# A change to a kernel

A Trainium2 kernel in raw Bass. Each change is traced through the code before it is run; then its result is given, and at the end why.

## The inputs

From the reference program:

~~~python
kernel_name = 'mk_seq_preln_d1_jaxref_r8_30298d'
_drawn_inputs = setup_inputs
def setup_inputs(seed: int=0):
    np.random.seed(seed)
    _w = jnp.asarray
    def _L0_attn_setup():
        import jax, jax.numpy as jnp
        import numpy as np
        D_MODEL = 128
        N_HEADS = 16
        D_HEAD = D_MODEL // N_HEADS
        B, L = (2, 256)
        key = jax.random.key(seed)
        ks = jax.random.split(key, 9)
        s = 1.0 / np.sqrt(D_MODEL)
        inp = {'x': jax.random.normal(ks[0], (B, L, D_MODEL), dtype=jnp.float32)}
        for i, name in enumerate(['wq', 'wk', 'wv', 'wo']):
            inp[name + '_w'] = jax.random.normal(ks[1 + 2 * i], (D_MODEL, D_MODEL), dtype=jnp.float32) * s
            inp[name + '_b'] = jax.random.normal(ks[2 + 2 * i], (D_MODEL,), dtype=jnp.float32) * 0.01
        return inp
    _L0_attn_in = _L0_attn_setup()
    def _L0_ffn_setup():
        import jax, jax.numpy as jnp
        import numpy as np
        NUM_EXPERTS = 8
        TOP_K = 2
        key = jax.random.key(seed)
        ks = jax.random.split(key, 6)
        B, S, D, H, E = (4, 128, 128, 256, NUM_EXPERTS)
        x = jax.random.normal(ks[0], (B, S, D), dtype=jnp.float32)
        Wg = jax.random.normal(ks[1], (D, E), dtype=jnp.float32) * 0.02
        W1 = jax.random.normal(ks[2], (E, D, H), dtype=jnp.float32) * 0.02
        b1 = jax.random.normal(ks[3], (E, H), dtype=jnp.float32) * 0.02
        W2 = jax.random.normal(ks[4], (E, H, D), dtype=jnp.float32) * 0.02
        b2 = jax.random.normal(ks[5], (E, D), dtype=jnp.float32) * 0.02
        return {'x': x, 'Wg': Wg, 'W1': W1, 'b1': b1, 'W2': W2, 'b2': b2}
    _L0_ffn_in = _L0_ffn_setup()
    _d = {'L0_attn_x': _L0_attn_in['x'], 'L0_attn_wq_w': _L0_attn_in['wq_w'], 'L0_attn_wq_b': _L0_attn_in['wq_b'], 'L0_attn_wk_w': _L0_attn_in['wk_w'], 'L0_attn_wk_b': _L0_attn_in['wk_b'], 'L0_attn_wv_w': _L0_attn_in['wv_w'], 'L0_attn_wv_b': _L0_attn_in['wv_b'], 'L0_attn_wo_w': _L0_attn_in['wo_w'], 'L0_attn_wo_b': _L0_attn_in['wo_b'], 'L0_ffn_Wg': _L0_ffn_in['Wg'], 'L0_ffn_W1': _L0_ffn_in['W1'], 'L0_ffn_b1': _L0_ffn_in['b1'], 'L0_ffn_W2': _L0_ffn_in['W2'], 'L0_ffn_b2': _L0_ffn_in['b2']}
    _x0 = _d['L0_attn_x']
    _d['L0_attn_x'] = jax.random.normal(jax.random.fold_in(jax.random.key(seed), 1), (8, 512, 128), dtype=_x0.dtype)
    del _x0
    return _d
def setup_inputs(seed=0):
    import zlib
    import numpy as np
    out = dict(_drawn_inputs(seed))
    spreads = {}
    factors = {'L0_attn_wq_b': 5.877,
     'L0_attn_wk_b': 8.0,
     'L0_attn_wv_b': 8.0,
     'L0_attn_wo_b': 200.0,
     'L0_ffn_Wg': 21.42,
     'L0_ffn_W1': 24.238,
     'L0_ffn_b1': 178.831,
     'L0_ffn_W2': 8.0,
     'L0_ffn_b2': 200.0}
    for name, (base, spread) in spreads.items():
        noise = np.random.default_rng([zlib.crc32(name.encode()), seed]).standard_normal(out[name].shape)
        drawn = base * np.exp(spread * noise) if base else spread * noise
        out[name] = jnp.asarray(drawn.astype(out[name].dtype))
    for name, factor in factors.items():
        out[name] = (out[name] * factor).astype(out[name].dtype)
    return out
~~~

## The kernel

This version passes the check below. Parts that the changes do not touch are left out, as marked.

~~~python
from contextlib import ExitStack
import concourse.bass as bass
from concourse import mybir
ALU = mybir.AluOpType
ACT = mybir.ActivationFunctionType
AX_X = mybir.AxisListType.X
F32 = mybir.dt.float32
BF16 = mybir.dt.bfloat16
I32 = mybir.dt.int32
U32 = mybir.dt.uint32
P = 128
HEADS = 16
DH = P // HEADS
EPS = 1e-5
def wait(eng, sem, value, most=None):
    if isinstance(value, int):
        value = value if most is None else min(value, most)
        if value <= 0:
            return
    eng.wait_ge(sem, value)
# ... lines 21 to 23 left out
        for lag, stage in stages:
            if 0 <= s - lag < n_tiles:
                stage(s - lag)
def preln_linear_attention_moe(nc, x, w_qkv, b_qkv, w_o, b_o, w_gate, w1, b1, w2, b2, out):
    B, L, D = x.shape
    E, _, H = w1.shape
    T = L // P
    N = B * T
    TOKENS = N * P
    HC = H // P
    OUTER = D * DH
    K = 2
    ROW = D + 2
    REGION = TOKENS + P
    PAD_BLOCK = E * REGION
    NOWHERE = K * TOKENS
    G = 16
    W = 4
    READ = 8
    STATE_AFTER = 7
    BLOCKS = (K * TOKENS + E * (P - 1)) // P
    EARLY = 5
# ... lines 46 to 52 stand in the diff
    RING = 4
    OUTER_RING = 4
    QKV_RING = 3 * T
    AHEAD = [range(0, T), range(T, 2 * T), range(2 * T, N)]
    assert D == P and T == 4 and H == HC * P
    with ExitStack() as ctx:
        def sb(name, shape, dt=F32):
            return ctx.enter_context(nc.sbuf_tensor(name, shape, dt))
        def sem(name):
            return ctx.enter_context(nc.semaphore(name))
        dispatched = nc.dram_tensor("dispatched", [PAD_BLOCK + P, ROW], F32, kind="Internal").ap()
        returned = nc.dram_tensor("returned", [K * TOKENS, D], F32, kind="Internal").ap()
        ident = sb("ident", [P, P])
        causal = sb("causal", [P, P])
        earlier = sb("earlier", [P, P], BF16)
        ones = sb("ones", [P, P], BF16)
        headmask = sb("headmask", [P, P])
        expert_no = sb("expert_no", [P, E])
# ... lines 71 to 80 left out
        bias_parts = sb("bias_parts", [P, 4 * D], BF16)
        wo_sb = sb("wo_sb", [P, D])
        wg_sb = sb("wg_sb", [P, E])
# ... lines 84 to 91 left out
        eps = sb("eps", [P, 1])
        first_log = sb("first_log", [P, 1])
        log1 = sb("log1", [P, N])
        log2 = sb("log2", [P, N])
        stats = sb("stats", [P, N, 6])
        mv = sb("mv", [P, N, 2])
# ... lines 98 to 101 left out
        qT = sb("qT", [P, T, P])
        qkv = sb("qkv", [P, QKV_RING, 3 * D])
        outer = back[:, 0:OUTER_RING * OUTER].rearrange("p (r f) -> p r f", r=OUTER_RING)
        state = sb("state", [P, T, D])
        prod = back[:, OUTER_RING * OUTER:(OUTER_RING + 2) * OUTER].rearrange("p (r f) -> p r f", r=2)
        o_sb = sb("o_sb", [P, RING, D])
        oT = sb("oT", [P, RING, P])
# ... lines 109 to 111 left out
        norm2 = sb("norm2", [P, N, 2])
        rows = sb("rows", [P, N, K, ROW])
        xn2T = sb("xn2T", [P, RING, P])
        gmax = sb("gmax", [P, T])
        shifted = sb("shifted", [P, T, E])
# ... lines 117 to 150 left out
        ps = ctx.enter_context(nc.psum_tensor("ps", [P, 8, 512], F32))
        ps_run = [ps[:, 2:4, :], ps[:, 4:6, :]]
        ps_qkv = ps[:, 0, 0:3 * D]
        ps_lg = ps[:, 0, 3 * D:3 * D + T * E].rearrange("p (t e) -> p t e", t=T)
        ps_state = ps[:, 1, 0:D]
        ps_expert = ps[:, 1, D:D + E]
        ps_T1 = ps[:, 6, 0:P]
        ps_qT = ps[:, 6, P:2 * P]
        ps_oT = ps[:, 6, 2 * P:3 * P]
# ... lines 160 to 167 stand in the diff
        passed, fills, ident_done, masks_done, ids_done, consts = (
            sem("passed"), sem("fills"), sem("ident_done"), sem("masks_done"), sem("ids_done"), sem("consts"))
        x_in = [sem(f"x_in{b}") for b in range(B)]
        w_qkv_in, w_o_in, w_g_in, w_ffn = sem("w_qkv_in"), sem("w_o_in"), sem("w_g_in"), sem("w_ffn")
        bias_in, bias_step, bias_done = sem("bias_in"), sem("bias_step"), sem("bias_done")
        eps_done, first_done = sem("eps_done"), sem("first_done")
        stats_raw, stats_done, log1_done, rstd_done, norm_done = sem("stats_raw"), sem("stats_done"), sem("log1_done"), sem("rstd_done"), sem("norm_done")
        xn_done, T1_done, xnT_done = sem("xn_done"), sem("T1_done"), sem("xnT_done")
        qkv_mm, qkv_done, qT_mm, qT_done = sem("qkv_mm"), sem("qkv_done"), sem("qT_mm"), sem("qT_done")
        outer_pool, outer_dve, run_done, kv_done, state_done = sem("outer_pool"), sem("outer_dve"), sem("run_done"), sem("kv_done"), sem("state_done")
        prod_done, o_done, oT_mm, oT_done = sem("prod_done"), sem("o_done"), sem("oT_mm"), sem("oT_done")
# ... lines 179 to 184 stand in the diff
        chosen_done, pick_done, picked_done, before_done, place_mm = (
            sem("chosen_done"), sem("pick_done"), sem("picked_done"), sem("before_done"), sem("place_mm"))
        placeof_done, slot_done, dispatch_first, dispatch_rest = sem("placeof_done"), sem("slot_done"), sem("dispatch_first"), sem("dispatch_rest")
        cnt_mm, cnt_read, table_step, end_row_done, pads_done = sem("cnt_mm"), sem("cnt_read"), sem("table_step"), sem("end_row_done"), sem("pads_done")
        table_done = [sem("first_table_done"), sem("rest_table_done")]
        b2_in, b2_step, b2_done = sem("b2_in"), sem("b2_step"), sem("b2_done")
        xt_in = [sem(f"xt_in{t}") for t in range(G)]
        TX_done, xT_done, w1_done, h_mm, hT_done, y_mm, y_done = (
            sem("TX_done"), sem("xT_done"), sem("w1_done"), sem("h_mm"), sem("hT_done"), sem("y_mm"), sem("y_done"))
        return_done = [sem(f"return_done{t}") for t in range(G)]
        back_in = [sem(f"back_in{u}") for u in range(len(CLOSING))]
        first_added, both_added = sem("first_added"), sem("both_added")
        stored = sem("stored")
        def tile(g):
            return x_sb[:, g * P:(g + 1) * P]
        def states(g):
            return (T - 1) * (g // T) + g % T if g >= 0 else 0
# ... lines 202 to 205 left out
        def batches(g):
            return (g + 1) // T if g >= 0 else 0
# ... lines 208 to 223 left out
        def block_step(stages, k):
            for lag, stage in stages:
                if 0 <= k - lag < BLOCKS:
                    stage(k - lag)
# ... lines 228 to 232 left out
        def _(sp):
# ... lines 234 to 251 left out
            row_of = {}
# ... lines 253 to 280 left out
        def _(pool):
# ... lines 282 to 328 left out
            def b2_split(g):
# ... lines 330 to 339 left out
                elif g == 9:
# ... lines 341 to 346 left out
                    pool.tensor_tensor(b2_parts[64:65, :], b2_bc[64:65, :], b2_middle[64:65, :], ALU.subtract).then_inc(b2_done, 1)
                    pool.wait_ge(b2_done, 3)
            def send_back(n):
                wait(pool, y_done, n + 1)
                apart(pool)
                pool.indirect_dma_start(
# ... lines 353 to 370 stand in the diff
            act.wait_ge(bias_step, 1)
            for part in range(3):
# ... lines 373 to 376 left out
            act.activation(first_log[:, :], eps[:, :], ACT.Ln).then_inc(first_done, 1)
            def deviation1(n):
                own = AHEAD[n]
                act.wait_ge(stats_done, own.stop)
                act.activation(log1[:, own.start:own.stop], mv[:, own.start:own.stop, 1], ACT.Ln, bias=eps[:, 0:1]).then_inc(log1_done, 1)
# ... lines 382 to 386 left out
            def mean2_out(g):
                wait(act, x2_done, g + 1)
                act.activation(unread[:, 0, :], tile(g), ACT.Identity, scale=-1.0 / D,
                               accum_out=mean2[:, g:g + 1]).then_inc(mean2_done, 1)
            def spread2_out(g):
                wait(act, mean2_done, g + 1)
                act.activation(unread[:, 1, :], tile(g), ACT.Square, bias=mean2[:, g:g + 1],
                               accum_out=spread2[:, g:g + 1]).then_inc(spread2_done, 1)
            def variance_log2(g):
                wait(act, spread2_done, g + 1)
                act.activation(log2[:, g:g + 1], spread2[:, g:g + 1], ACT.Ln, bias=eps[:, 0:1], scale=1.0 / D).then_inc(log2_done, 1)
            def scale2_out(g):
                wait(act, log2_done, g + 1)
                act.activation(norm2[:, g, 0:1], log2[:, g:g + 1], ACT.Exp, scale=-0.5).then_inc(rstd2_done, 1)
            def shift2_out(g):
                wait(act, rstd2_done, g + 1)
                act.activation(norm2[:, g, 1:2], mean2[:, g:g + 1], ACT.Identity, scale=norm2[:, g, 0:1]).then_inc(norm2_done, 1)
            def chosen(g):
                if g % T < T - 1:
                    return
                b = g // T
                wait(act, ids_done, 1)
                wait(act, grec_done, b + 1)
                for u in range(T):
                    act.activation(rows[:, g + 1 - T + u, :, D + 1], top[:, u, 0:K], ACT.Identity,
                                   scale=grec[:, u:u + 1]).then_inc(chosen_done, 1)
            def normalize(g):
                wait(act, norm_done, 1 + (g >= AHEAD[1].start) + (g >= AHEAD[2].start))
                wait(act, T1_done, g + 1 - RING)
                act.activation(xn[:, g % RING, :], tile(g), ACT.Identity, bias=norm[:, g, 1:2],
                               scale=norm[:, g, 0:1]).then_inc(xn_done, 1)
# ... lines 418 to 421 left out
            def qkv_out(g):
                old = g - QKV_RING
# ... lines 424 to 426 left out
                wait(act, prod_done, old + 1)
                wait(act, kv_done, states(old - old % T + T - 1))
                act.activation(qkv[:, g % QKV_RING, :], ps_qkv, ACT.Identity).then_inc(qkv_done, 1)
            def exponentials(g):
                if g % T < T - 1:
                    return
                wait(act, shift_done, batches(g))
# ... lines 434 to 441 stand in the diff
            def qT_out(g):
                if g % T == 0:
# ... lines 444 to 450 stand in the diff
                act.activation(oT[:, g % RING, :], ps_oT, ACT.Identity).then_inc(oT_done, 1)
# ... lines 452 to 458 stand in the diff
                    part, at = numbers(b1_at, n)
                    act.wait_ge(table_done[part], 3)
                    bias_at.update(enumerate(read(mybir.EngineType.Activation, at, (E - 1) * HC), n))
            def xT_out(n):
                wait(act, TX_done, n + 1)
                wait(act, h_mm, n + 1 - W)
                act.activation(xT[:, n % W, :], ps_x, ACT.Identity).then_inc(xT_done, 1)
            def hT_out(n):
# ... lines 467 to 470 left out
                for c in range(HC):
                    act.activation(hT[:, n % W, c, :], ps_h[n % 2][:, c * P:(c + 1) * P], ACT.Relu,
                                   bias=b1_col[:, bass.ds(bias_at[n] + c, 1)]).then_inc(hT_done, 1)
            block_stages = [(1, xT_out), (3, hT_out), (-3, bias_registers)]
            tile_stages = [(10, mean2_out), (12, exponentials), (10, spread2_out), (0, qkv_out), (10, variance_log2), (11, xn2T_out), (10, scale2_out),
# ... lines 476 to 491 stand in the diff
                act.dma_start(out_t[g // T][:, g % T:g % T + tiles, :],
                              x_sb[:, g * D:(g + tiles) * D].rearrange("p (t d) -> p t d", t=tiles)).then_inc(stored, 16)
        @block.vector
        def _(dve):
            dve.memset(bias_bc[:, :], 0.0).then_inc(bias_step, 1)
            dve.memset(eps[:, :], EPS).then_inc(eps_done, 1)
            dve.memset(ident[:, :], 0.0).then_inc(fills, 1)
# ... lines 499 to 506 left out
            def mean1_out(b):
                own = range(b * T, (b + 1) * T)
                dve.wait_ge(x_in[b], 16)
                for g in own:
                    dve.bn_stats(stats[:, g, :], tile(g)).then_inc(stats_raw, 1)
                for g in own:
                    dve.wait_ge(stats_raw, g + 1)
                    dve.bn_aggr(mv[:, g, :], stats[:, g, :]).then_inc(stats_done, 1)
            def scale1_out(n):
                own = AHEAD[n]
                dve.wait_ge(rstd_done, n + 1)
                dve.scalar_tensor_tensor(out=norm[:, own.start:own.stop, 1], in0=mv[:, own.start:own.stop, 0], scalar=-1.0,
                                         in1=norm[:, own.start:own.stop, 0], op0=ALU.mult, op1=ALU.mult).then_inc(norm_done, 1)
            def scales_ahead(g):
                if g == 0:
# ... lines 522 to 528 stand in the diff
                wait(dve, qkv_done, g + 1)
                wait(dve, run_done, g + 1 - OUTER_RING)
                k = heads(qkv[:, g % QKV_RING, D:2 * D]).unsqueeze(2).to_broadcast([P, HEADS, DH, DH])
                v = heads(qkv[:, g % QKV_RING, 2 * D:3 * D]).unsqueeze(3).to_broadcast([P, HEADS, DH, DH])
                dve.tensor_tensor(outer[:, g % OUTER_RING, :].rearrange("p (h b a) -> p h b a", h=HEADS, b=DH), k, v,
                                  ALU.mult).then_inc(outer_dve, 1)
            def attend(g):
                wait(dve, run_done, g + 1)
                wait(dve, qkv_done, g + 1)
                wait(dve, o_done, g - 1)
                q = heads(qkv[:, g % QKV_RING, 0:D]).unsqueeze(2).to_broadcast([P, HEADS, DH, DH])
                run = ps_run[g % 2].rearrange("p u f -> p (u f)").rearrange("p (h b a) -> p h b a", h=HEADS, b=DH)
                dve.tensor_tensor(prod[:, g % 2, :].rearrange("p (h b a) -> p h b a", h=HEADS, b=DH), run, q,
                                  ALU.mult).then_inc(prod_done, 1)
            def state_out(g):
                if g % T == 0:
                    return
                wait(dve, kv_done, states(g))
                wait(dve, oT_mm, g + 1 - T)
                dve.tensor_tensor(state[:, g % T, :], ps_state, headmask[:, :], ALU.mult).then_inc(state_done, 1)
            def attend_sum(g):
                wait(dve, prod_done, g + 1)
                wait(dve, oT_mm, g + 1 - RING)
                dve.tensor_reduce(o_sb[:, g % RING, :], prod[:, g % 2, :].rearrange("p (f a) -> p f a", a=DH),
# ... lines 553 to 565 stand in the diff
                b = g // T
                wait(dve, exp_done, b + 1)
                wait(dve, chosen_done, T * b)
                for u in range(T):
                    dve.max(top[:, u, :], expd[:, u, :]).then_inc(top_done, 1)
                dve.tensor_reduce(gsum[:, :], expd[:, :, :], AX_X, ALU.add).then_inc(gsum_done, 1)
                for u in range(T):
                    wait(dve, top_done, T * b + u + 1)
                    apart(dve)
# ... lines 575 to 584 stand in the diff
                wait(dve, pick_done, b + 1)
                with nc.allow_low_precision("zero or one is exact in bfloat16"):
                    dve.tensor_reduce(picked[:, b, 0:T, :], pick[:, :, :, :].rearrange("p t k e -> p t e k"),
                                      AX_X, ALU.add).then_inc(picked_done, 1)
                wait(dve, picked_done, b + 1)
                wait(dve, before_done, b + 1)
                with nc.allow_low_precision("whole numbers up to 64 are exact in bfloat16"):
                    dve.tensor_reduce(picked[:, b + 1, T, :], picked[:, b, :, :].rearrange("p t e -> p e t"),
                                      AX_X, ALU.add).then_inc(before_done, 1)
            def places(g):
                if g % T < T - 1:
                    return
                b = g // T
                wait(dve, place_mm, b + 1)
                dve.tensor_tensor(place_of[:, :, :, :], pick[:, :, :, :], ps_place.unsqueeze(2).to_broadcast([P, T, K, E]),
                                  ALU.mult).then_inc(placeof_done, 1)
                wait(dve, placeof_done, b + 1)
                with nc.allow_low_precision("a single term of each sum is not zero"):
                    dve.tensor_reduce(slot[:, b * T * K:(b + 1) * T * K].rearrange("p (t k) -> p t k", t=T), place_of[:, :, :, :],
                                      AX_X, ALU.add).then_inc(slot_done, 1)
# ... lines 605 to 636 left out
            def count_first():
                dve.wait_ge(cnt_mm, 1)
                dve.tensor_copy(cnt_i[:, 0:E], ps_cnt).then_inc(cnt_read, 1)
            def first_table():
                dve.wait_ge(consts, N_CONSTS)
                dve.wait_ge(cnt_read, 1)
                step(dve.tensor_scalar(cnt_i[:, 0:E], cnt_i[:, 0:E], P.bit_length() - 1, None, ALU.arith_shift_right))
                step(dve.tensor_copy(n_full[:, :], cnt_i[:, 0:E]))
                step(dve.tensor_tensor_scan(end_full[:, :], one_row[:, 0:E], n_full[:, :], 0.0, ALU.mult, ALU.add))
                step(dve.tensor_scalar(jump[0][:, :], n_full[:, :], -float(P), float(REGION), ALU.mult, ALU.add))
                step(dve.tensor_tensor(past[0], block_no[:, 0:FIRST].unsqueeze(2).to_broadcast([1, FIRST, E]),
                                       end_full[:, :].unsqueeze(1).to_broadcast([1, FIRST, E]), ALU.is_ge))
                step(dve.tensor_reduce(expert_f[0][:, :], past[0], AX_X, ALU.add))
                experts_of(0)
                rows_from(0, FIRST, E)
                step(dve.tensor_tensor(row_f[0][:, :], row_f[0][:, :], block_row[:, 0:FIRST], ALU.add))
                dve.tensor_scalar(row_at[0][:, :], row_f[0][:, :], float(PAD_BLOCK), None, ALU.min).then_inc(table_done[0], 1)
            def left_by_first():
                step(dve.memset(end_first[:, 0:1], 0.0))
                step(dve.tensor_scalar(end_first[:, 1:E + 1], end_full[:, :], float(FIRST), None, ALU.min))
                step(dve.tensor_tensor(taken[:, 0:E], end_first[:, 1:E + 1], end_first[:, 0:E], ALU.subtract))
                step(dve.memset(expert_step[:, :], 1.0))
# ... lines 659 to 665 stand in the diff
                step(dve.tensor_scalar(cnt_i[:, :], cnt_i[:, :], P.bit_length() - 1, None, ALU.arith_shift_right))
# ... lines 667 to 678 stand in the diff
                step(dve.scalar_tensor_tensor(out=jump[1][:, :], in0=n_rest[:, :], scalar=-float(P), in1=jump[1][:, :],
                                              op0=ALU.mult, op1=ALU.add))
                rows_from(1, REST, QE)
                step(dve.scalar_tensor_tensor(out=row_f[1][:, :], in0=row_f[1][:, :], scalar=start_row[:, 0:1], in1=block_row[:, 0:REST],
                                              op0=ALU.add, op1=ALU.add))
                dve.tensor_scalar(row_at[1][:, :], row_f[1][:, :], float(PAD_BLOCK), None, ALU.min).then_inc(table_done[1], 1)
# ... lines 685 to 695 left out
            def y_weighted(n):
                wait(dve, y_mm, n + 1)
                wait(dve, return_done[n % G], 16 * (n // G))
                dve.tensor_scalar(y_sb[:, n % G, :], ps_y, xt[:, n % G, D + 1:D + 2], None, ALU.mult).then_inc(y_done, 1)
# ... lines 700 to 726 stand in the diff
                dve.wait_ge(back_in[u], 16)
                dve.tensor_tensor(x2_u, x2_u, y_u[:, :, 0, :], ALU.add).then_inc(first_added, 1)
                dve.wait_ge(first_added, u + 1)
                dve.tensor_tensor(x2_u, x2_u, y_u[:, :, 1, :], ALU.add).then_inc(both_added, 1)
        @block.tensor
        def _(pe):
            def transpose1(g):
                wait(pe, xn_done, g + 1)
                wait(pe, xnT_done, g)
                wait(pe, oT_done, g - 8)
                pe.transpose(ps_T1, xn[:, g % RING, :], ident[:, :]).then_inc(T1_done, 1)
# ... lines 738 to 752 left out
            def sum_state(g):
                if g % T == 0:
                    return
                u = g - 1
                if g == 1:
                    pe.wait_ge(expert_done, 1)
                wait(pe, qkv_done, g)
                wait(pe, state_done, states(g) - 1)
                pe.matmul(ps_state, qkv[:, u % QKV_RING, D:2 * D], qkv[:, u % QKV_RING, 2 * D:3 * D],
                          start=(u % T == 0), stop=True, skip_group_check=True).then_inc(kv_done, 1)
            def running_sums(g):
# ... lines 764 to 767 left out
                for u in range(2):
                    mm = pe.matmul(ps_run[g % 2][:, u, :], causal[:, :], outer[:, g % OUTER_RING, 512 * u:512 * (u + 1)],
                                   start=True, stop=True)
                mm.then_inc(run_done, 1)
            def o_transposed(g):
                wait(pe, o_done, g + 1)
                wait(pe, oT_done, g)
                wait(pe, qT_done, states(min(g + 1, N - 1)))
                wait(pe, xn2T_done, g - 3)
                mm = pe.matmul(ps_oT, o_sb[:, g % RING, :], ident[:, :], start=True, stop=(g % T == 0))
                if g % T:
                    wait(pe, state_done, states(g))
                    mm = pe.matmul(ps_oT, state[:, g % T, :], qT[:, g % T, :], start=False, stop=True)
                mm.then_inc(oT_mm, 1)
# ... lines 782 to 789 stand in the diff
                pe.matmul(ps_att, ones[:, :], bias_parts[:, 3 * D:4 * D], start=False, stop=True).then_inc(att_mm, 1)
            def transpose2(g):
                wait(pe, rows_done, g + 1)
                wait(pe, oT_done, g + 4, N)
                wait(pe, xn2T_done, g)
                pe.transpose(ps_T2, rows[:, g, 0, 0:D], ident[:, :]).then_inc(T2_done, 1)
            def gate(g):
                wait(pe, xn2T_done, g + 1)
                wait(pe, qkv_done, g + 12, N)
                wait(pe, shift_done, batches(g - 1))
                if g == 0:
                    pe.wait_ge(w_g_in, 16)
                pe.matmul(ps_lg[:, g % T, :], xn2T[:, g % RING, :], wg_sb[:, :], start=True, stop=True).then_inc(lg_mm, 1)
            def rank(g):
                if g % T < T - 1:
                    return
                b = g // T
                if b == 0:
# ... lines 808 to 814 stand in the diff
                    pe.matmul(ps_place[:, u + 1:T, :], ones[:, :],
                              picked[:, b, u, :].unsqueeze(1).to_broadcast([P, T - 1 - u, E]),
                              start=False, stop=False, skip_group_check=True)
                pe.matmul(ps_place, ones[:, :], picked[:, b, T, :].unsqueeze(1).to_broadcast([P, T, E]),
                          start=False, stop=False, skip_group_check=True)
                pe.matmul(ps_place, ones[:, :], region_h[:, :].unsqueeze(1).to_broadcast([P, T, E]),
                          start=False, stop=True, skip_group_check=True).then_inc(place_mm, 1)
            pe.wait_ge(ident_done, 1)
# ... lines 823 to 833 stand in the diff
                if n % READ == 0:
                    part, at = numbers(w2_at, n)
                    pe.wait_ge(table_done[part], 3)
                    w2_from.update(enumerate(read(mybir.EngineType.PE, at, (E - 1) * D), n))
            def transpose_x(n):
                if n == 0:
                    pe.wait_ge(prod_done, N)
                pe.wait_ge(xt_in[n % G], 16 * (n // G + 1))
                wait(pe, xT_done, n)
                pe.transpose(ps_x, xt[:, n % G, 0:D], ident[:, :]).then_inc(TX_done, 1)
            def hidden(n):
# ... lines 845 to 847 left out
                for c in range(HC):
                    mm = pe.matmul(ps_h[n % 2][:, c * P:(c + 1) * P], w1_of[:, n % W, c * P:(c + 1) * P], xT[:, n % W, :],
                                   start=True, stop=True)
                mm.then_inc(h_mm, 1)
            def output(n):
# ... lines 853 to 858 left out
                    pe.matmul(ps_y, hT[:, n % W, c, :], w2_sb[:, c, bass.ds(w2_from[n], D)], start=(c == 0), stop=False)
                pe.matmul(ps_y, ones[:, :], b2_parts[:, bass.ds(w2_from[n], D)], start=False, stop=True).then_inc(y_mm, 1)
# ... lines 861 to 883 stand in the diff
           L0_attn_wo_w, L0_attn_wo_b, L0_ffn_Wg, L0_ffn_W1, L0_ffn_b1, L0_ffn_W2, L0_ffn_b2):
    import numpy as np
# ... lines 886 to 907 left out
~~~

## The check

Each version is built for the chip and then run in the instruction-level simulator with its race detector on. The run must end, and the outputs must be finite and agree with the reference within bounds. A version can fail by a data race, a semaphore race, a deadlock, NaN or inf, wrong values, a read of memory that it has not written, or a refusal by the build. The simulator fills memory that was never written with NaN and refuses most reads of bytes that still belong to an earlier tile.

## Change 1, to the kernel above

~~~diff
--- before.py
+++ after.py
@@ -46,7 +46,6 @@
     FIRST = (K * EARLY * L - E * (P - 1)) // P
     FIRST -= FIRST % READ
     REST = BLOCKS - FIRST
-    STEPS = 2
     GROUPS = (B - 2, B - 1, B)
     QE = len(GROUPS) * E
     CLOSING = [(b * T, T) for b in range(B - 1)] + [((B - 1) * T + u, T // 2) for u in range(0, T, T // 2)]
@@ -160,8 +159,12 @@
         ps_T2 = ps[:, 6, 3 * P:4 * P]
         ps_att = ps[:, 7, 0:P]
         ps_place = ps[:, 7, P:P + T * E].rearrange("p (t e) -> p t e", t=T)
-        ps_cnt = ps[0:1, 7, P + T * E:P + T * E + E]
-        ps_cnts = ps[0:1, 7, P + T * E:P + T * E + QE]
+        ps_cnt = ps[0:1, 1, D + E:D + 2 * E]
+        ps_cnts = ps[0:1, 1, D + E:D + E + QE]
+        ps_qT_last = [ps[:, 0, 0:P], ps[:, 0, P:2 * P]]
+        ps_att_last = [ps[:, 7, 0:P], ps[:, 5, 0:P], ps[:, 4, 0:P], ps[:, 5, 0:P]]
+        ps_T2_last = [ps[:, 2, 0:P], ps[:, 3, 0:P]]
+        ps_lg_last = ps[:, 1, 2 * D:2 * D + T * E].rearrange("p (t e) -> p t e", t=T)
         ps_x = ps[:, 2, 0:P]
         ps_h = [ps[:, 3 + u, 0:H] for u in range(2)]
         ps_y = ps[:, 5, 0:D]
@@ -179,6 +182,8 @@
         att_mm, x2_done = sem("att_mm"), sem("x2_done")
         mean2_done, spread2_done, log2_done, rstd2_done, norm2_done = (
             sem("mean2_done"), sem("spread2_done"), sem("log2_done"), sem("rstd2_done"), sem("norm2_done"))
+        last_raw, last_stats, last_log, last_rstd, last_norm = (
+            sem("last_raw"), sem("last_stats"), sem("last_log"), sem("last_rstd"), sem("last_norm"))
         rows_done, T2_done, xn2T_done, lg_mm = sem("rows_done"), sem("T2_done"), sem("xn2T_done"), sem("lg_mm")
         gmax_done, shift_done, exp_done, gsum_done = sem("gmax_done"), sem("shift_done"), sem("exp_done"), sem("gsum_done")
         expert_done, grec_done, top_done, topi_done = sem("expert_done"), sem("grec_done"), sem("top_done"), sem("topi_done")
@@ -353,18 +358,13 @@
                     out=returned[:, :], out_offset=bass.IndirectOffsetOnAxis(ap=xt[:, n % G, D:D + 1].bitcast(I32), axis=0),
                     in_=y_sb[:, n % G, :], in_offset=None,
                     bounds_check=K * TOKENS - 1, oob_is_err=False).then_inc(return_done[n % G], 16)
-            sent = 0
             for s in range(N + 16):
                 if s >= 16:
                     dispatch(s - 16)
                 if s < N:
                     outer_product(s)
                     b2_split(s)
-                more = 2 if s == T * (EARLY + 1) + 15 else 1 if s >= T * (EARLY + 1) + 16 else 0
-                for _ in range(more):
-                    send_back(sent)
-                    sent += 1
-            for n in range(sent, BLOCKS):
+            for n in range(BLOCKS):
                 send_back(n)
         @block.scalar
         def _(act):
@@ -434,8 +434,16 @@
                 wait(act, topi_done, g + 1 - T)
                 wait(act, gsum_done, batches(g) - 1)
                 act.activation(expd[:, :, :], shifted[:, :, :], ACT.Exp).then_inc(exp_done, 1)
+            def last_deviation():
+                act.wait_ge(last_stats, T)
+                act.activation(log2[:, N - T:N], mv[:, N - T:N, 1], ACT.Ln, bias=eps[:, 0:1]).then_inc(last_log, 1)
+                act.wait_ge(last_log, 1)
+                act.activation(norm2[:, N - T:N, 0], log2[:, N - T:N], ACT.Exp, scale=-0.5).then_inc(last_rstd, 1)
             def rows_out(g):
-                wait(act, norm2_done, g + 1)
+                if g < N - T:
+                    wait(act, norm2_done, g + 1)
+                else:
+                    act.wait_ge(last_norm, 1)
                 wait(act, x2_done, g + 1)
                 act.activation(rows[:, g, :, 0:D], tile(g).unsqueeze(1).to_broadcast([P, K, D]), ACT.Identity,
                                bias=norm2[:, g, 1:2], scale=norm2[:, g, 0:1]).then_inc(rows_done, 1)
@@ -444,7 +452,7 @@
                     return
                 wait(act, qT_mm, states(g))
                 wait(act, oT_mm, g + 1 - T)
-                act.activation(qT[:, g % T, :], ps_qT, ACT.Identity).then_inc(qT_done, 1)
+                act.activation(qT[:, g % T, :], ps_qT if g < N - 2 else ps_qT_last[g + 2 - N], ACT.Identity).then_inc(qT_done, 1)
             def oT_out(g):
                 wait(act, oT_mm, g + 1)
                 wait(act, att_mm, g + 1 - RING)
@@ -452,7 +460,7 @@
             def xn2T_out(g):
                 wait(act, T2_done, g + 1)
                 wait(act, lg_mm, g + 1 - RING)
-                act.activation(xn2T[:, g % RING, :], ps_T2, ACT.Identity).then_inc(xn2T_done, 1)
+                act.activation(xn2T[:, g % RING, :], ps_T2 if g < N - 7 else ps_T2_last[g % 2], ACT.Identity).then_inc(xn2T_done, 1)
             bias_at = {}
             def bias_registers(n):
                 if n % READ == 0:
@@ -476,16 +484,47 @@
                            (-1, xnT_out), (10, shift2_out), (6, qT_out), (10, rows_out), (-2, normalize), (7, oT_out), (13, chosen),
                            (-2, deviations_ahead)]
             deviation1(0)
-            k = -3
-            for s in range(-2, N + 13):
+            for s in range(-2, N + 3):
                 for lag, stage in tile_stages:
                     if 0 <= s - lag < N:
                         stage(s - lag)
-                if s >= N + 4:
-                    for _ in range(STEPS):
-                        block_step(block_stages, k)
-                        k += 1
-            for k in range(k, BLOCKS + 3):
+            def row_of(g):
+                mean2_out(g)
+                spread2_out(g)
+                variance_log2(g)
+                scale2_out(g)
+                shift2_out(g)
+                rows_out(g)
+            qT_out(N - 3)
+            exponentials(N - 2 * T - 1)
+            oT_out(N - 4)
+            qT_out(N - 2)
+            row_of(N - 7)
+            qT_out(N - 1)
+            oT_out(N - 3)
+            xn2T_out(N - 8)
+            chosen(N - 2 * T - 1)
+            row_of(N - 6)
+            oT_out(N - 2)
+            row_of(N - 5)
+            oT_out(N - 1)
+            xn2T_out(N - 7)
+            xn2T_out(N - 6)
+            xn2T_out(N - 5)
+            last_deviation()
+            exponentials(N - T - 1)
+            rows_out(N - 4)
+            rows_out(N - 3)
+            xn2T_out(N - 4)
+            rows_out(N - 2)
+            xn2T_out(N - 3)
+            rows_out(N - 1)
+            chosen(N - T - 1)
+            xn2T_out(N - 2)
+            xn2T_out(N - 1)
+            exponentials(N - 1)
+            chosen(N - 1)
+            for k in range(-3, BLOCKS + 3):
                 block_step(block_stages, k)
             for u, (g, tiles) in enumerate(CLOSING):
                 act.wait_ge(both_added, u + 1)
@@ -522,7 +561,7 @@
                     scale1_out(2)
             def add_residual(g):
                 wait(dve, att_mm, g + 1)
-                dve.tensor_tensor(tile(g), ps_att, tile(g), ALU.add).then_inc(x2_done, 1)
+                dve.tensor_tensor(tile(g), ps_att if g < N - T else ps_att_last[g + T - N], tile(g), ALU.add).then_inc(x2_done, 1)
             def outer_product(g):
                 if g % 2 == 0:
                     return
@@ -553,13 +592,23 @@
                                   AX_X, ALU.add).then_inc(o_done, 1)
             def over_e(ap):
                 return ap[:, :].unsqueeze(2).to_broadcast([P, T, E])
+            def last_statistics(g):
+                dve.wait_ge(x2_done, g + 1)
+                dve.bn_stats(stats[:, g, :], tile(g)).then_inc(last_raw, 1)
+                dve.wait_ge(last_raw, g + 1 - (N - T))
+                dve.bn_aggr(mv[:, g, :], stats[:, g, :]).then_inc(last_stats, 1)
+            def last_shift():
+                dve.wait_ge(last_rstd, 1)
+                dve.scalar_tensor_tensor(out=norm2[:, N - T:N, 1], in0=mv[:, N - T:N, 0], scalar=-1.0, in1=norm2[:, N - T:N, 0],
+                                         op0=ALU.mult, op1=ALU.mult).then_inc(last_norm, 1)
             def softmax_start(g):
                 if g % T < T - 1:
                     return
+                logits = ps_lg if g < N - 1 else ps_lg_last
                 wait(dve, lg_mm, g + 1)
-                dve.tensor_reduce(gmax[:, :], ps_lg, AX_X, ALU.max).then_inc(gmax_done, 1)
+                dve.tensor_reduce(gmax[:, :], logits, AX_X, ALU.max).then_inc(gmax_done, 1)
                 wait(dve, gmax_done, batches(g))
-                dve.tensor_tensor(shifted[:, :, :], ps_lg, over_e(gmax), ALU.subtract).then_inc(shift_done, 1)
+                dve.tensor_tensor(shifted[:, :, :], logits, over_e(gmax), ALU.subtract).then_inc(shift_done, 1)
             def softmax_end(g):
                 if g % T < T - 1:
                     return
@@ -575,10 +624,11 @@
                     dve.max_index(top_i[:, u, :], top[:, u, :], expd[:, u, :]).then_inc(topi_done, 1)
                 wait(dve, topi_done, g + 1)
                 wait(dve, expert_done, 1)
-                if g + STATE_AFTER < N:
+                if g + STATE_AFTER < N - 2:
                     wait(dve, kv_done, states(g + STATE_AFTER))
+                numbers_e = ps_expert if g + STATE_AFTER < N - 2 else expert_no[:, :]
                 dve.tensor_tensor(pick[:, :, :, :], top_i[:, :, 0:K].unsqueeze(3).to_broadcast([P, T, K, E]),
-                                  ps_expert.unsqueeze(1).unsqueeze(1).to_broadcast([P, T, K, E]),
+                                  numbers_e.unsqueeze(1).unsqueeze(1).to_broadcast([P, T, K, E]),
                                   ALU.is_equal).then_inc(pick_done, 1)
                 wait(dve, gsum_done, b + 1)
                 dve.reciprocal(grec[:, :], gsum[:, :]).then_inc(grec_done, 1)
@@ -659,7 +709,7 @@
                 for q in range(1, len(GROUPS)):
                     step(dve.memset(expert_step[:, q * E - 1:q * E], float(1 - E)))
                 step(dve.memset(start_row[:, QE:QE + 1], float(PAD_BLOCK)))
-            def rest_table():
+            def rest_ends():
                 dve.wait_ge(cnt_mm, 2)
                 dve.tensor_tensor(end_row[:, :], ps_cnts[:, QE - E:QE], region_of[0:1, 0:E], ALU.add).then_inc(end_row_done, 1)
                 step(dve.tensor_scalar(cnt_i[:, :], ps_cnts, float(P - 1), None, ALU.add))
@@ -667,12 +717,14 @@
                 step(dve.tensor_copy(taken[:, E:QE + E], cnt_i[:, :]))
                 step(dve.tensor_tensor(n_rest[:, :], taken[:, E:QE + E], taken[:, 0:QE], ALU.subtract))
                 step(dve.tensor_tensor_scan(end_rest[:, :], one_row[:, :], n_rest[:, :], 0.0, ALU.mult, ALU.add))
+            def rest_experts():
                 with nc.allow_low_precision("zero or one is exact in bfloat16"):
                     step(dve.tensor_tensor(past[1], block_no[:, 0:REST].unsqueeze(2).to_broadcast([1, REST, QE]),
                                            end_rest[:, :].unsqueeze(1).to_broadcast([1, REST, QE]), ALU.is_ge))
                 step(dve.tensor_tensor(skipped[1], past[1], expert_step[:, :].unsqueeze(1).to_broadcast([1, REST, QE]), ALU.mult))
                 step(dve.tensor_reduce(expert_f[1][:, :], skipped[1], AX_X, ALU.add))
                 experts_of(1)
+            def rest_rows():
                 step(dve.scalar_tensor_tensor(out=start_row[:, 0:QE], in0=taken[:, 0:QE], scalar=float(P), in1=region_of[:, :],
                                               op0=ALU.mult, op1=ALU.add))
                 step(dve.tensor_tensor(jump[1][:, :], start_row[:, 1:QE + 1], start_row[:, 0:QE], ALU.subtract))
@@ -700,27 +752,37 @@
             block_stages = [(5, y_weighted), (0, w1_out), (-3, registers)]
             tile_stages = [(5, add_residual), (9, softmax_end), (1, attend_sum), (8, softmax_start), (0, attend), (0, scales_ahead),
                            (9, places), (2, state_out), (-2, outer_product)]
-            k = -3
-            for s in range(-2, N + 9):
+            for s in range(-2, N):
                 for lag, stage in tile_stages:
                     if 0 <= s - lag < N:
                         stage(s - lag)
-                    if s == N and stage is add_residual:
-                        count_first()
-                if s == N:
-                    first_table()
-                elif s == N + 3:
-                    left_by_first()
-                if s > N:
-                    for _ in range(STEPS):
-                        block_step(block_stages, k)
-                        k += 1
-            for _ in range(2 * STEPS):
+            count_first()
+            state_out(N - 2)
+            add_residual(N - 5)
+            softmax_end(N - 2 * T - 1)
+            attend_sum(N - 1)
+            state_out(N - 1)
+            places(N - 2 * T - 1)
+            for g in range(N - T, N):
+                add_residual(g)
+                last_statistics(g)
+            last_shift()
+            softmax_start(N - T - 1)
+            softmax_end(N - T - 1)
+            places(N - T - 1)
+            first_table()
+            left_by_first()
+            softmax_start(N - 1)
+            softmax_end(N - 1)
+            places(N - 1)
+            for k in range(-3, BLOCKS + 5):
                 block_step(block_stages, k)
-                k += 1
-            rest_table()
-            for k in range(k, BLOCKS + 5):
-                block_step(block_stages, k)
+                if k == 6:
+                    rest_ends()
+                elif k == 9:
+                    rest_experts()
+                elif k == 12:
+                    rest_rows()
             for u, (g, tiles) in enumerate(CLOSING):
                 x2_u = x_sb[:, g * D:(g + tiles) * D].rearrange("p (t d) -> p t d", t=tiles)
                 y_u = back[:, g * K * D:(g + tiles) * K * D].rearrange("p (t k d) -> p t k d", t=tiles, k=K)
@@ -782,8 +844,6 @@
             def project_out(g):
                 wait(pe, oT_done, g + 1)
                 wait(pe, x2_done, g)
-                if g == N - T:
-                    pe.wait_ge(cnt_read, 1)
                 if g == 0:
                     pe.wait_ge(w_o_in, 16)
                 pe.matmul(ps_att, oT[:, g % RING, :], wo_sb[:, :], start=True, stop=False)
@@ -808,7 +868,7 @@
                     pe.wait_ge(consts, 4)
                 wait(pe, picked_done, b + 1)
                 wait(pe, before_done, b + 1)
-                wait(pe, x2_done, g + 5, N)
+                wait(pe, x2_done, g + 5, N - T + 1)
                 wait(pe, placeof_done, b)
                 pe.matmul(ps_place, earlier[:, :], picked[:, b, 0:T, :], start=True, stop=False, skip_group_check=True)
                 for u in range(T - 1):
@@ -823,11 +883,10 @@
             pe.wait_ge(w_qkv_in, 16)
             def count_first():
                 pe.wait_ge(before_done, EARLY + 1)
-                pe.wait_ge(placeof_done, EARLY)
+                pe.wait_ge(state_done, states(N - 3) - 1)
                 pe.matmul(ps_cnt, ones[:, 0:1], picked[:, EARLY, T, :], start=True, stop=True).then_inc(cnt_mm, 1)
             def count_groups():
                 pe.wait_ge(before_done, B + 1)
-                pe.wait_ge(placeof_done, B)
                 pe.matmul(ps_cnts, ones[:, 0:1], picked[:, GROUPS[0]:B + 1, T, :], start=True, stop=True).then_inc(cnt_mm, 1)
             w2_from = {}
             def registers(n):
@@ -861,23 +920,88 @@
             block_stages = [(2, hidden), (0, transpose_x), (4, output), (-3, registers)]
             tile_stages = [(3, running_sums), (11, gate), (5, q_transposed), (7, o_transposed), (5, sum_state), (-1, project),
                            (-2, transpose1), (10, transpose2), (7, project_out), (12, rank)]
-            k = -3
-            for s in range(-2, N + 12):
-                if s == N + 3:
-                    pe.wait_ge(x2_done, N - T)
-                    count_first()
+            for s in range(-2, N + 3):
                 for lag, stage in tile_stages:
+                    if s == N + 2 and stage is sum_state:
+                        count_first()
                     if 0 <= s - lag < N:
                         stage(s - lag)
-                if s >= N + 4:
-                    for _ in range(STEPS):
-                        block_step(block_stages, k)
-                        k += 1
-            for _ in range(STEPS):
-                block_step(block_stages, k)
-                k += 1
+            def last_q_transposed(g):
+                wait(pe, qkv_done, N)
+                wait(pe, shift_done, batches(N - 2 * T - 1))
+                pe.transpose(ps_qT_last[g + 2 - N], qkv[:, g % QKV_RING, 0:D], ident[:, :]).then_inc(qT_mm, 1)
+            def last_state(g):
+                wait(pe, cnt_read, 1)
+                sum_state(g)
+            def last_o_transposed(g):
+                wait(pe, o_done, g + 1)
+                wait(pe, oT_done, g)
+                wait(pe, qT_done, states(N - 3))
+                wait(pe, xn2T_done, N - 7)
+                mm = pe.matmul(ps_oT, o_sb[:, g % RING, :], ident[:, :], start=True, stop=(g % T == 0))
+                if g % T:
+                    wait(pe, qT_done, states(g))
+                    wait(pe, state_done, states(g))
+                    mm = pe.matmul(ps_oT, state[:, g % T, :], qT[:, g % T, :], start=False, stop=True)
+                mm.then_inc(oT_mm, 1)
+            def last_project_out(g):
+                wait(pe, oT_done, g + 1)
+                if g == N - T:
+                    wait(pe, x2_done, N - T)
+                else:
+                    wait(pe, prod_done, N)
+                if g == N - 1:
+                    wait(pe, x2_done, N - 2)
+                att = ps_att_last[g + T - N]
+                pe.matmul(att, oT[:, g % RING, :], wo_sb[:, :], start=True, stop=False)
+                pe.matmul(att, ones[:, :], bias_parts[:, 3 * D:4 * D], start=False, stop=True).then_inc(att_mm, 1)
+            def last_transpose2(g):
+                wait(pe, rows_done, g + 1)
+                wait(pe, prod_done, N - 1)
+                if g >= N - 5:
+                    wait(pe, xn2T_done, g - 1)
+                pe.transpose(ps_T2_last[g % 2], rows[:, g, 0, 0:D], ident[:, :]).then_inc(T2_done, 1)
+            def last_gate(g):
+                wait(pe, xn2T_done, g + 1)
+                if g < N - T:
+                    wait(pe, qT_done, states(N - 1))
+                    wait(pe, shift_done, batches(N - 2 * T - 1))
+                else:
+                    wait(pe, state_done, states(N - 1))
+                logits = ps_lg if g < N - T else ps_lg_last
+                pe.matmul(logits[:, g % T, :], xn2T[:, g % RING, :], wg_sb[:, :], start=True, stop=True).then_inc(lg_mm, 1)
+            last_q_transposed(N - 2)
+            last_q_transposed(N - 1)
+            last_o_transposed(N - 4)
+            last_state(N - 2)
+            last_project_out(N - 4)
+            last_o_transposed(N - 3)
+            last_state(N - 1)
+            last_project_out(N - 3)
+            last_transpose2(N - 7)
+            last_gate(N - 8)
+            last_o_transposed(N - 2)
+            rank(N - 2 * T - 1)
+            last_project_out(N - 2)
+            last_transpose2(N - 6)
+            last_o_transposed(N - 1)
+            last_project_out(N - 1)
+            last_transpose2(N - 5)
+            last_gate(N - 7)
+            last_gate(N - 6)
+            last_gate(N - 5)
+            last_transpose2(N - 4)
+            last_transpose2(N - 3)
+            last_gate(N - 4)
+            last_transpose2(N - 2)
+            last_gate(N - 3)
+            rank(N - T - 1)
+            last_transpose2(N - 1)
+            last_gate(N - 2)
+            last_gate(N - 1)
+            rank(N - 1)
             count_groups()
-            for k in range(k, BLOCKS + 4):
+            for k in range(-3, BLOCKS + 4):
                 block_step(block_stages, k)
 _OUT = (8, 512, 128)
 def kernel(L0_attn_x, L0_attn_wq_w, L0_attn_wq_b, L0_attn_wk_w, L0_attn_wk_b, L0_attn_wv_w, L0_attn_wv_b,
~~~

### Trace

1. Hunks in order.
 - `STEPS` is removed.
 - `ps_cnt`/`ps_cnts` move from bank 7 to bank 1, columns 136 up. New views: `ps_qT_last` (bank 0), `ps_att_last` (banks 7, 5, 4, 5), `ps_T2_last` (banks 2, 3), `ps_lg_last` (bank 1, columns 256:288).
 - Five semaphores `last_*` are added.
 - Pool: all `send_back` calls move after the tile loop.
 - Act: `last_deviation` is added, `rows_out`, `qT_out` and `xn2T_out` pick operands by g, and the loop stops at s = N+2 with a hand-written tail after it.
 - Vector: `last_statistics` and `last_shift` are added, `softmax_start` picks its logits, `softmax_end` takes `expert_no` late, `rest_table` splits in three, and the loop stops at s = N-1 with a tail.
 - Tensor: `project_out` drops its `cnt_read` wait, `rank` caps its `x2_done` wait, `count_first`/`count_groups` change waits, the loop stops at s = N+2, and seven `last_*` helpers form a tail.

2. Constants: B = 8, T = 4, N = 32, E = 8, QE = 24. `states(g)` is 3*(g//4) + g%4, so states(27) = 21, states(28) = 21, states(29) = 22, states(30) = 23, states(31) = 24. `batches(23)` = 6.

3. Counts in bank 1. Does the `start=True` matmul of `count_first` spoil the running accumulation in `ps_state`? The PSUM page of the Trainium skill says such a matmul clears the written bits of the bank in the quadrants it writes. The call comes in trip s = 34, just before `sum_state(29)`, where u = 28 and `start=(u % T == 0)` is true. The earlier group has been read: `pe.wait_ge(state_done, states(N - 3) - 1)` waits for 21, which is `state_out(27)`. No open group is cut.

4. The count is read by the vector engine from bank 1 while PE may write `ps_state` there. `sum_state(29)` follows the count with no `cnt_read` wait. However, the vector loop's last trip, s = 31, runs `state_out(29)`, which waits `kv_done` >= 22, so `sum_state(29)` has completed before `count_first()` on that engine. The next writer is held by `wait(pe, cnt_read, 1)` in `last_state`. Ordered both ways.

5. `expert_no` in place of `ps_expert`: from g = 23 on, g + 7 = 30 is not below N - 2 = 30, so the SBUF tensor is used. It is a legal operand at partition 0. Its writer, and the instruction that increments `expert_done`, are in omitted lines. For g = 19 the wait `kv_done` >= states(26) remains, and `sum_state(27)` needs `state_out(26)`, later on the same vector queue. No bank conflict appears there.

6. `ps_qT_last` in bank 0. `last_q_transposed(30)` waits `qkv_done` >= 32 and `shift_done` >= 6, so `ps_qkv` and the logits through tile 23 have been read. PE then writes the second half with `last_q_transposed(31)`: could Act be reading the first half in the same bank? Act's tail runs `oT_out(N - 4)` before `qT_out(N - 2)`, and that `oT_out` waits for a PE matmul behind both transposes. PE matmuls complete in program order, so the read is after both writes, provided that `oT_out(28)` can run at all.

7. That proviso needs the tail of Act against the tail of PE. Where does Act's loop leave each stage? Last trip s = 34: `(11, xn2T_out)` gives g = 23, `(7, oT_out)` gives g = 27, `(6, qT_out)` gives g = 28, and the lag-10 stages give g = 24. So on leaving the loop `xn2T_done` can be at most 24 and `oT_done` 28.
 The tail then issues, in this order: `qT_out(29)`, `exponentials(23)`, `oT_out(28)`, `qT_out(30)`, `row_of(25)`, `qT_out(31)`, `oT_out(29)`, and only then `xn2T_out(N - 8)`, that is, tile 24.

8. PE's tail issues `last_q_transposed(30)`, `last_q_transposed(31)`, `last_o_transposed(28)`. The waits of the last:
 - `wait(pe, o_done, g + 1)`: 29, from `attend_sum(28)` in vector trip s = 29. Reached.
 - `wait(pe, oT_done, g)`: 28, from `oT_out(27)` in Act trip s = 34. Reached.
 - `wait(pe, qT_done, states(N - 3))`: 22, from `qT_out(29)`, first in Act's tail. Its own `qT_mm` >= 22 comes from `q_transposed(29)` in PE trip s = 34. Reached.
 - `wait(pe, xn2T_done, N - 7)`: 25. The only increment of `xn2T_done` is in `xn2T_out`, one per tile, so 25 needs `xn2T_out(24)`.

9. What does Act need to reach `xn2T_out(24)`? It must pass `oT_out(28)`, whose first wait is `wait(act, oT_mm, g + 1)` = 29. `oT_mm` rises once per o transpose; PE's loop issued tiles 0 to 27, giving 28. The 29th increment is on `last_o_transposed(28)` itself.
 So PE holds `last_o_transposed(28)` until `xn2T_out(24)`, and Act's queue holds `xn2T_out(24)` behind `oT_out(28)`, which waits for `last_o_transposed(28)`. Waits are met in program order on each queue, so neither side can move.

10. Could the helper weaken either wait? `wait` returns early only for value <= 0, and `most` is not given; 25 and 29 both stand. Could the old order have hidden the same demand? For g = 28 the old `o_transposed` also asked `wait(pe, xn2T_done, g - 3)` = 25, but in the old Act trip s = 35 the list put `xn2T_out` (24) ahead of `oT_out` (28), so it was met. The hand-written tail reversed these two.

11. Do the queues get as far as this? PE trip s = 34: `gate(23)` needs `xn2T_done` 24 from Act's trip 34, and `transpose2(24)` needs `rows_done` 25 from `rows_out(24)` in that trip. `oT_out(27)` needs `o_transposed(27)`, which asks `xn2T_done` 24, issued ahead of it on Act. `exponentials(23)` needs `shift_done` 6 from vector trip s = 31, `topi_done` 20 and `gsum_done` 5 from `softmax_end(19)` in trip 28. All of these can be met, so the stall is reached.

12. Remaining places. The vector engine goes on to `add_residual(27)` and `softmax_end(23)`, then to `add_residual(28)`, which needs `att_mm` 29, behind the blocked PE matmul. It cannot help Act or PE. The later bank changes (`ps_att_last`, `ps_T2_last`, `ps_lg_last`) lie beyond the stall and never execute. The Pool change only delays `send_back`.

13. Weighing: no race was found before the tails, and the new operands seen are legal. The cycle in steps 7 to 9 does not depend on timing. The forecast is a deadlock between PE at `last_o_transposed(N - 4)` and Act at `oT_out(N - 4)`.

Verdict before the run: it deadlocks (chance of passing: 3 in 100).

### Result

The version failed with a data race.

~~~text
PsumBankConflict: PSUM bank conflict (core 0): PE WRITE(ps) and the earlier Activation READ(ps) both use PSUM bank 6, partitions 0-31, and nothing orders them: the earlier instruction is Activation instruction #358 and engine PE is only synchronized with Activation instructions through #357.
Prior Instruction I-2466 : ACT Activation wait:S[oT_mm]>=26 out=[dt.float32@qT_set+128:[[512, 128], [1, 128]]] in=[dt.float32@ps_set+3200:[[4096, 128], [1, 128]], 0, 1, 0] func=ActivationFunctionType.Identity  update:S[qT_done]++1
Current Instruction I-6838 :  PE Matmult wait:S[xn2T_done]>=24 out=[dt.float32@ps_set+3456:[[4096, 128], [1, 128]]] in=[dt.float32@ident_set:[[128, 128], [1, 128]], dt.float32@rows_set+6240:[[8320, 128], [1, 128]]] start_tensor_calc=True stop_tensor_calc=True is_transpose=True tile_size=(128, 128) tile_position=(0, 0)  update:S[T2_done]++1
~~~

## Trying a fix

The PE write is `transpose2(24)`: rows offset 6240 is 24 * 260, and 3456 is `ps_T2`. The Activation read is `qT_out(29)`: 3200 is `ps_qT`, and `oT_mm` >= 26 is 29 + 1 - 4. Both use bank 6. PE's waits, `xn2T_done` 24 and `oT_done` 28, end in Act trip 34, before this read. Formerly trip 35 ran `xn2T_out(24)`, which waits `T2_done` 25, ahead of `qT_out(29)`. The tail puts `xn2T_out(N - 8)` behind `qT_out(N - 3)`, and the order is lost. A repair can restore it. A wait in `transpose2` for `qT_done` would leave the deadlock of steps 7 to 9: `last_o_transposed(28)` needs `xn2T_done` 25, while Act holds that increment behind `oT_out(28)`. Moving `xn2T_out(N - 8)` to the head of the tail mends both.

~~~diff
--- before.py
+++ after.py
@@ -496,4 +496,5 @@
                 shift2_out(g)
                 rows_out(g)
+            xn2T_out(N - 8)
             qT_out(N - 3)
             exponentials(N - 2 * T - 1)
@@ -503,5 +504,4 @@
             qT_out(N - 1)
             oT_out(N - 3)
-            xn2T_out(N - 8)
             chosen(N - 2 * T - 1)
             row_of(N - 6)
~~~

`xn2T_out(24)` needs `T2_done` 25 and `lg_mm` 21, both from PE's loop, whose last transpose needs only Act's trip 34, so the move brings no cycle. `qT_out(29)` then follows `transpose2(24)`, and `last_o_transposed(28)` gets `xn2T_done` 25 before `oT_out(28)`. Recounting the later tails gives waits that are met and ordered bank reuse. The remaining risk lies in left-out lines on buffers, the tables and the Sync queue, which the first fault may have hidden. Chance of passing: 86 in 100.

The patched version passed the check.

The run confirms that the moved line clears the reported pair and that the finished order neither deadlocks nor races in the simulator; the patched version was not run on a chip. It cures the fault and keeps the rest of the hand-written tail. `qT_out(29)` waits behind `transpose2(24)` again, as before the change; `exponentials(23)` now waits behind it too, which in the old trip 35 it did not, since it stood ahead of `xn2T_out(24)`. A `T2_done` wait of 25 before `qT_out(N - 3)` would order the pair too, but leave the cycle.

## Why change 1 failed

The deciding rule is the one on the Trainium skill's PSUM page: two engines on one bank and quadrant collide even at different columns. Before the change no semaphore held PE back from that read. The protection lay on Act's own queue, through the `T2_done` wait of `xn2T_out(24)` and the order of two entries in `tile_stages`, and the hand-written tail did not carry it over.

An overlap on a chip raises `PSUM_COLLISION` and mostly gives the reader wrong data, so a run on a chip could give wrong results; not run.

The trace in hindsight. Step 13 closed with "no race was found before the tails", but no step compared the last loop trip of PE with the first tail entry of Act in bank 6. Step 8 asked only whether `qT_out(29)` could be reached, and step 11 only whether the waits of `transpose2(24)` could be met. `ps_qT` and `ps_T2` both being `ps[:, 6, ...]`, with no `qT_done` wait in `transpose2`, was the sign to follow.

Step 10 saw the reversed list order but used it only against `oT_out(28)`. The cycle of steps 7 to 9 stands on the printed waits, yet lies after `transpose2(24)`, so the failing run stopped before it. The patched version does not have it: `xn2T_out(24)` now precedes `oT_out(28)`.

The first sentence of step 12 is false: the vector tail issues `state_out(N - 2)` before `add_residual(N - 5)`. It needs `kv_done` 23 from `last_state(30)`, behind the blocked PE matmul, so vector stops there. That it cannot help Act or PE still holds.

Step 1 has two slips that do not bear on the result: the tensor tail has six `last_*` helpers, not seven, and `rows_out` picks its wait by g, not an operand.

To carry over. When a staged loop is cut short and its last trips are written out by hand, list for each PSUM bank and quadrant the other engines' instructions that may still be to come or in flight, those of the loop's last trip included, and check that each read or write that has moved is still ordered with them by some wait, be it its own, one ahead of it on its queue, or one on the other engine's queue. Do this before looking for a later deadlock.
